# A change to a kernel

A Trainium2 kernel in raw Bass. Each change is traced through the code before it is run; then its result is given, and at the end why.

## The inputs

From the reference program:

~~~python
kernel_name = 'mk_xattn_ffn_d1_seqx_r4_45d182'
~~~

The reference program's inputs, by name, type and shape:

~~~text
x: float32 [32, 128, 256]
ctx_2048: float32 [32, 128, 512]
mask_BxS2_fk1: float32 [32, 128]
L0_xattn_W_src: float32 [512, 512]
L0_xattn_b_src: float32 [512]
L0_xattn_W_tgt: float32 [256, 256]
L0_xattn_b_tgt: float32 [256]
L0_xattn_W_out: float32 [256, 512]
L0_xattn_b_out: float32 [256]
L0_ffn_w1_w: float32 [1024, 256]
L0_ffn_w1_s: float32 [1024]
L0_ffn_w2_w: float32 [1024, 256]
L0_ffn_w2_s: float32 [1024]
L0_ffn_h1_w: float32 [1024, 1024]
L0_ffn_h1_s: float32 [1024]
L0_ffn_h2_w: float32 [1024, 1024]
L0_ffn_h2_s: float32 [1024]
L0_ffn_w3_w: float32 [256, 1024]
L0_ffn_w3_s: float32 [256]
~~~

## The kernel

This version passes the check below. Parts that the changes do not touch are left out, as marked.

~~~python
import numpy as np
import concourse.bass as bass
from concourse import mybir
from contextlib import ExitStack
F32, F32R, I32 = mybir.dt.float32, mybir.dt.float32r, mybir.dt.int32
U16, BF16 = mybir.dt.uint16, mybir.dt.bfloat16
ALU, ACT, AX = mybir.AluOpType, mybir.ActivationFunctionType, mybir.AxisListType
P = 128
B, D, DC, HID = 32, 256, 512, 1024
HEADS, DH = 8, 32
NB = 2
T = NB * P
TILES = B // NB
KD, KC, KH = D // P, DC // P, HID // P
ROWS = P // DH
SCALE = 1.0 / float(np.sqrt(DH))
EPS = 1e-5
CH = 1024
CHUNKS = 2 * KD + 2 * KH + KH * D // CH
EARLY = 2 * KD
WARM = 10
PAD = 8
MASKED = -3.0e38
# ... lines 24 to 30 stand in the diff
    gate_done=4, up_done=4, sil_ready=8, g_ready=8, mid_done=8, gelu_ready=16,
    hi_ready=12, h_ready=12, out_done=2, scaled=1, y_ready=2, stored=16,
)
def program(nc, x, ctxT, mask_row, mask_col, wsT, wvT, wtT, woT, b_cols, b_v, b_out, w1T, w2T, h1T, h2T,
            w3T, s_cols, s3, out):
    st = ExitStack()
    with st:
        def sb(name, shape, dt=F32):
            return st.enter_context(nc.sbuf_tensor(name, shape, dt))
# ... lines 40 to 48 left out
        WK, WV = sb("WK", [P, KC, D]), sb("WV", [P, KC, D])
        WQ, WO = sb("WQ", [P, KD, D]), sb("WO", [P, 2 * KD, D])
        bcols = sb("bcols", [P, 2 * KD])
        scols = sb("scols", [P, 4 * KH])
        bv_bc, bo_bc, s3_bc = sb("bv_bc", [P, D]), sb("bo_bc", [P, D]), sb("s3_bc", [P, D])
        ident = sb("ident", [P, P])
        neg_half = sb("neg_half", [P, NB])
        act_set = sb("act_set", [P, 1])
        low_bits, low_most, most = sb("low_bits", [P, CHUNKS]), sb("low_most", [P, 2]), sb("most", [1, 2])
        look_out = sb("look_out", [P, 2, CH], BF16)
        flag = sb("flag", [1, 2], I32)
        x_in, xb, cT = sb("x_in", [P, NB, D]), sb("xb", [P, NB, D]), sb("cT", [P, KC, T])
        mrow, mcol, mbias = sb("mrow", [P, T]), sb("mcol", [P, NB]), sb("mbias", [P, T])
# ... lines 62 to 65 left out
        xn, xnT, xnO = sb("xn", [P, NB, D]), sb("xnT", [P, KD, T]), sb("xnO", [P, KD, T])
        kT, qT = sb("kT", [P, KD, T]), sb("qT", [P, KD, T])
        vb, v = sb("vb", [P, NB, D]), sb("v", [P, NB, D])
# ... lines 69 to 83 left out
        cT_1 = tile1_home[:, 0:KC, :]
        x_in_1 = tile1_home[:, KC:KC + NB * D // T, :]
        mrow_1 = mrow_home[:, 0, :]
        def cT_of(a):
            return cT_1 if isinstance(a, int) and a == 1 else cT[:]
        def x_of(a):
            return x_in_1 if isinstance(a, int) and a == 1 else x_in[:]
        def mrow_of(a):
            return mrow_1 if isinstance(a, int) and a == 1 else mrow[:]
        F = [st.enter_context(nc.psum_tensor(f"F{i}", [P, 2, T], F32)) for i in range(2)]
        G = [st.enter_context(nc.psum_tensor(f"G{i}", [P, 2 * T], F32)) for i in range(2)]
# ... lines 95 to 103 stand in the diff
            return G[0][:].rearrange("p (h t) -> p h t", h=2), G[1][:].rearrange("p (h t) -> p h t", h=2)
        def sem(name):
            return st.enter_context(nc.semaphore(name))
# ... lines 107 to 109 left out
        ctx_loaded_1 = sem("ctx_loaded_1")
        mrow_loaded = sem("mrow_loaded")
        mrow_loaded_1 = sem("mrow_loaded_1")
        mcol_loaded = sem("mcol_loaded")
# ... lines 114 to 120 left out
        xt_done = sem("xt_done")
        k_done = sem("k_done")
        q_done = sem("q_done")
        v_done = sem("v_done")
        xnT_ready = sem("xnT_ready")
        xnO_ready = sem("xnO_ready")
        kT_ready = sem("kT_ready")
        qT_ready = sem("qT_ready")
        vb_ready = sem("vb_ready")
        v_ready = sem("v_ready")
        scores_done = sem("scores_done")
        masked = sem("masked")
# ... lines 133 to 136 left out
        probs_ready = sem("probs_ready")
        pt_done = sem("pt_done")
        ptA_ready = sem("ptA_ready")
        ptV_ready = sem("ptV_ready")
# ... lines 141 to 146 left out
        x1_ready = sem("x1_ready")
# ... lines 148 to 156 left out
        sil_ready = sem("sil_ready")
        g_ready = sem("g_ready")
# ... lines 159 to 161 left out
        h_ready = sem("h_ready")
# ... lines 163 to 166 left out
        consts_ready = sem("consts_ready")
        act_set_ready = sem("act_set_ready")
        wk_loaded = sem("wk_loaded")
        wq_loaded = sem("wq_loaded")
        wv_loaded = sem("wv_loaded")
        wo_loaded = sem("wo_loaded")
        bias_loaded = sem("bias_loaded")
        bv_loaded = sem("bv_loaded")
        bo_loaded = sem("bo_loaded")
        scales_loaded = sem("scales_loaded")
        s3_loaded = sem("s3_loaded")
        chunk_loaded = [sem(f"chunk_loaded{n}") for n in range(CHUNKS)]
        chunk_cast = sem("chunk_cast")
# ... lines 180 to 185 stand in the diff
        stats_seen = sem("stats_seen")
        def at(name, tile, k):
            value = tile * PER[name] + k
            return max(value, 0) if isinstance(value, int) else value
        big = ((w1T, W1_raw, W1), (w2T, W2_raw, W2), (h1T, H1_raw, H1), (h2T, H2_raw, H2), (w3T, W3_raw, W3))
# ... lines 191 to 198 stand in the diff
            else:
                engine.wait_ge(x_loaded, 16 if isinstance(a, int) and a == 0 else at("x_loaded", a - 1, 16))
        def wait_ctx(engine, a):
            if isinstance(a, int) and a == 1:
                engine.wait_ge(ctx_loaded_1, 16)
            else:
                engine.wait_ge(ctx_loaded, 16 if isinstance(a, int) and a == 0 else at("ctx_loaded", a - 1, 16))
        def wait_mrow(engine, a):
            if isinstance(a, int) and a == 1:
# ... lines 208 to 210 left out
        def low_halves(n):
            return chunks[n][1].bitcast(U16).rearrange("p k (m two) -> p (k m) two", two=2)[:, :, 0]
        block = st.enter_context(nc.Block())
        @block.sync
        def _(sp):
# ... lines 216 to 218 left out
            def load_mask_row(m):
                last = 0 if isinstance(m, int) and m == 2 else m - 1
# ... lines 221 to 244 left out
            def tile(f, a, m):
# ... lines 246 to 248 left out
                if a is not None:
                    turn_p(a, 0)
                    turn_p(a, 1)
                if m is not None:
# ... lines 253 to 255 left out
            def load_chunks(ns):
                for n in ns:
# ... lines 258 to 280 stand in the diff
            load_mask_row(2)
# ... lines 282 to 305 stand in the diff
                tile(i, i + 1, i + 3)
            tile(TILES - 3, TILES - 2, None)
# ... lines 308 to 312 left out
        def _(pe):
            mm = nc.tensor.matmul
# ... lines 315 to 370 stand in the diff
                                     kT[rows, c, j * P:(j + 1) * P], start=True, stop=True)
# ... lines 372 to 378 stand in the diff
                    ins.then_inc(pt_done, 1)
            def attend_0(j):
                pe.wait_ge(v_ready, at("v_ready", 0, 2))
                pe.wait_ge(ptA_ready, j + 1)
                pe.wait_ge(ptV_ready, j + 1)
                for c in range(KD):
                    for r in range(ROWS):
                        h = c * ROWS + r
                        ins = mm(tail_banks[j][r * DH:(r + 1) * DH, c * P:(c + 1) * P], v[:, j, h * DH:(h + 1) * DH],
                                 pr[j][:, r, c, :], start=True, stop=True)
                ins.then_inc(av_done, 1)
            def out_proj_x_0(j):
                pe.wait_ge(xnO_ready, at("xnO_ready", 0, 1))
                pe.wait_ge(wo_loaded, 16)
# ... lines 393 to 399 stand in the diff
                pe.wait_ge(upd_ready, at("upd_ready", 0, j + 1))
                for k in range(KD):
                    ins = mm(o_banks[j][:, 0:D], upd[:, j, k, :], WO[:, KD + k, :], start=False, stop=k == KD - 1)
                ins.then_inc(o_done, 1)
            def transpose_x2_0(j):
                pe.wait_ge(xn2_ready, at("xn2_ready", 0, j + 1))
                for c in range(KD):
                    ins = nc.tensor.transpose(tail_banks[j][:, c * P:(c + 1) * P], xn2[:, j, c * P:(c + 1) * P], ident[:])
                ins.then_inc(x2t_done, 1)
            def attend(a):
                pe.wait_ge(v_ready, at("v_ready", a, 2))
# ... lines 411 to 414 left out
                for j in range(NB):
                    pe.wait_ge(p_loaded[j], at("p_loaded", a - 1, 64))
                    for c in range(KD):
                        for r in range(ROWS):
                            h = c * ROWS + r
                            to = G[0][r * DH:(r + 1) * DH, (j * KD + c) * P:(j * KD + c + 1) * P]
                            ins = mm(to.rearrange("p (t b) -> p t b", t=ROWS), v[:, j, h * DH:(h + 1) * DH],
# ... lines 422 to 437 left out
            def transpose_x2(a):
                pe.wait_ge(xn2_ready, at("xn2_ready", a, 2))
                pe.wait_ge(upd_ready, at("upd_ready", a, 2))
                for j in range(NB):
                    for c in range(KD):
                        ins = nc.tensor.transpose(G[0][:, c * T + j * P:c * T + (j + 1) * P],
                                                  xn2[:, j, c * P:(c + 1) * P], ident[:])
                ins.then_inc(x2t_done, 2)
            def part_product(bank, W, k, cols, part, first, last, general):
                if general:
                    return mm(bank, W[1][:, k, cols], part[:, k, :].bitcast(F32), start=first, stop=last)
                return mm(bank, W[0][:, k, cols], part[:, k, :], start=first, stop=last)
            def ffn_group(bank, W, cols, hi, lo, general, ready=None):
                kk = W[0].shape[1]
                for k in range(kk):
                    if ready is not None:
                        ready(k)
                    part_product(bank, W, k, cols, hi, k == 0, False, general)
                    ins = part_product(bank, W, k, cols, lo, False, k == kk - 1, general)
                return ins
# ... lines 458 to 464 stand in the diff
                elif q > 1:
                    pe.wait_ge(sil_ready, at("sil_ready", f, 2 * q - 2))
                for h in range(2):
                    cols = slice((2 * q + h) * P, (2 * q + h + 1) * P)
                    ins = ffn_group(gate_bank[:, h, :], (W1, W1_raw), cols, x2h, x2l, general)
# ... lines 470 to 475 stand in the diff
                    pe.wait_ge(g_ready, at("g_ready", f, 2 * q - 2))
                for h in range(2):
                    cols = slice((2 * q + h) * P, (2 * q + h + 1) * P)
                    ins = ffn_group(up_bank[:, h, :], (W2, W2_raw), cols, x2h, x2l, general)
                ins.then_inc(up_done, 1)
            def middle(f, q, half, general):
                W, hi, lo = ((H1, H1_raw), hAh, hAl) if q < 8 else ((H2, H2_raw), hBh, hBl)
                if half == 0 and q in (4, 8) and isinstance(f, int) and f == 0:
                    pe.wait_ge(chunk_cast, EARLY + (q // 4) * KH)
                if half == 0 and q == 4:
                    pe.wait_ge(sil_ready, at("sil_ready", f, KH))
# ... lines 487 to 494 left out
                ins = ffn_group(F[q % 2][:, half, :], W, slice(m * P, (m + 1) * P), hi, lo, general, ready)
                if half:
                    ins.then_inc(mid_done, 1)
            def ffn_out(f, general):
                if isinstance(f, int) and f == 0:
                    pe.wait_ge(chunk_cast, CHUNKS)
                for j, ks in ((0, range(6)), (1, range(6)), (0, (6, 7)), (1, (6, 7))):
                    if ks[0] == 0:
                        pe.wait_ge(gelu_ready, at("gelu_ready", f, 14 + 2 * j))
                    for k in ks:
                        if j == 0 and k % 2 == 0:
                            pe.wait_ge(h_ready, at("h_ready", f, 8 + k // 2 + 1))
                        for q, h in enumerate((hAh, hAl)):
                            first, last = k == 0 and q == 0, k == KH - 1 and q == 1
                            lhsT = h[:, k, j * P:(j + 1) * P]
                            if general:
                                ins = mm(F[j][:, 0, :], lhsT.bitcast(F32), W3_raw[:, k, :], start=first, stop=last)
                            else:
                                ins = mm(F[j][:, 0, :], lhsT, W3[:, k, :], start=first, stop=last)
                    if ks[-1] == KH - 1:
                        ins.then_inc(out_done, 1)
            def gates_part(f, a, n, general):
                first = isinstance(f, int) and f == 0
                if a is not None and not first:
# ... lines 519 to 527 stand in the diff
                    project_k(n, 0)
                    project_k(n, 1)
                    project_q(n)
                    project_v(n)
            def middle_part(f, a, general):
                for q in range(4, 12):
                    for half in range(2):
                        if a is not None and (q, half) == (8, 0):
                            attend(a)
                            out_proj(a)
                        if a is not None and (q, half) == (10, 0):
                            transpose_x2(a)
                        middle(f, q, half, general)
                ffn_out(f, general)
# ... lines 542 to 558 stand in the diff
                with pe.Fori(1, TILES - 2) as i:
                    gates_part(i, i + 1, i + 2, general)
                    middle_part(i, i + 1, general)
                gates_part(TILES - 2, TILES - 1, None, general)
                middle_part(TILES - 2, TILES - 1, general)
                gates_part(TILES - 1, None, None, general)
                middle_part(TILES - 1, None, general)
# ... lines 566 to 600 stand in the diff
                act.wait_ge(mid_done, at("mid_done", f, q - 3))
                for m in (0, 1):
                    col = KH + 2 * q + m
                    fn(g[:, q % 2, m, :], F[q % 2][:, m, :], ACT.Gelu,
                       scale=scols[:, col:col + 1]).then_inc(gelu_ready, 1)
            def copy_xnT(a):
# ... lines 607 to 613 stand in the diff
                fn(xnO[:], xnT[:], ACT.Copy).then_inc(xnO_ready, 1)
            def exps(a, j):
                act.wait_ge(negmax_ready, at("negmax_ready", a, j + 1))
                for r in range(ROWS):
                    for c in range(KD):
                        h = r * KD + c
                        ins = fn(pr[j][:, r, c, :], pr[j][:, r, c, :], ACT.Exp, bias=nmx[:, j, h:h + 1],
                                 scale=SCALE, accum_out=den[:, j, h:h + 1])
                ins.then_inc(exp_ready, 1)
            def scale_v(a):
                act.wait_ge(vb_ready, at("vb_ready", a, 1))
                act.wait_ge(mcol_loaded, at("mcol_loaded", a, 16))
                act.wait_ge(av_done, at("av_done", a - 1, 2))
                for j in range(NB):
                    fn(v[:, j, :], vb[:, j, :], ACT.Copy, scale=mcol[:, j:j + 1]).then_inc(v_ready, 1)
# ... lines 629 to 631 left out
            def copy_upd_0(j):
                act.wait_ge(av_done, at("av_done", 0, j + 1))
                fn(upd[:, j].rearrange("p c t -> p (c t)"), tail_banks[j][:, 0:KD * P], ACT.Copy).then_inc(upd_ready, 1)
# ... lines 635 to 642 left out
            def x2_hi(a):
                act.wait_ge(x2t_done, at("x2t_done", a, 2))
                act.wait_ge(up_done, at("up_done", a - 1, 4))
                fn(x2h[:].rearrange("p c t -> p (c t)"), G[0][:], ACT.Copy).then_inc(x2hi_ready, 2)
            def look(ns):
                for n in ns:
                    act.wait_ge(chunk_loaded[n], 16)
                    looked = on_act.index(n)
                    act.wait_ge(act_looked, max(looked - 1, 0))
                    fn(look_out[:, looked % 2, :], low_halves(n), ACT.Copy,
                       accum_out=low_bits[:, n:n + 1]).then_inc(act_looked, 1)
            def tile(f, a, n):
                first = isinstance(f, int) and f == 0
# ... lines 656 to 671 stand in the diff
                        copy_upd(a)
                        if n is not None:
                            scale_v(n)
                    if n is not None and q == 8:
                        keep_xnT(n)
                    if a is not None and q == 9:
                        x2_hi(a)
            act.wait_ge(consts_ready, 2)
# ... lines 680 to 698 stand in the diff
            tile(TILES - 2, TILES - 1, None)
            tile(TILES - 1, None, None)
        @block.vector
        def _(dve):
            V = nc.vector
            def keep_residual(f):
                dve.wait_ge(x1_ready, at("x1_ready", f, 2))
                dve.wait_ge(y_ready, at("y_ready", f - 1, 2))
                V.tensor_copy(res[:], x1[:]).then_inc(res_ready, 1)
            def ln1_stats(a):
# ... lines 709 to 713 left out
                for j in range(NB):
                    V.bn_aggr(mv1[:, j, :], st1[:, j, :]).then_inc(stats1, 1)
                dve.wait_ge(stats1, at("stats1", a, 4))
                V.tensor_scalar_add(ve1[:], mv1[:, :, 1], EPS).then_inc(veps1, 1)
            def ln1_apply(a):
                dve.wait_ge(rstd1, at("rstd1", a, 1))
                dve.wait_ge(xt_done, at("xt_done", a - 1, 1))
                for j in range(NB):
                    V.tensor_scalar(xn[:, j, :], x_of(a)[:, j, :], mv1[:, j, 0:1], rs1[:, j:j + 1],
                                        ALU.subtract, ALU.mult).then_inc(xn_ready, 1)
            def mask_bias(a):
# ... lines 725 to 734 stand in the diff
                dve.wait_ge(q_done, at("q_done", a, 1))
# ... lines 736 to 742 stand in the diff
                dve.wait_ge(v_ready, at("v_ready", a - 1, 2))
# ... lines 744 to 749 stand in the diff
                dve.wait_ge(mask_bias_ready, at("mask_bias_ready", a, 1))
                bias = mbias[:, j * P:(j + 1) * P].unsqueeze(1).unsqueeze(1).broadcast_to([P, ROWS, KD, P])
                V.tensor_tensor(pr[j][:], S[:, :, j, :, :], bias, ALU.add).then_inc(masked, 1)
            def row_max(a, j):
                dve.wait_ge(masked, at("masked", a, j + 1))
                V.tensor_reduce(mx[:, j, :], pr[j][:].rearrange("p r c s -> p (r c) s"),
                                AX.X, ALU.max).then_inc(max_ready, 1)
                dve.wait_ge(max_ready, at("max_ready", a, j + 1))
                dve.wait_ge(exp_ready, at("exp_ready", a - 1, j + 1))
                V.tensor_scalar_mul(nmx[:, j, :], mx[:, j, :], -SCALE).then_inc(negmax_ready, 1)
# ... lines 760 to 818 left out
            def gate_times_up(f, q):
                _, up_bank = gate_banks(q)
                dve.wait_ge(up_done, at("up_done", f, q + 1))
                dve.wait_ge(h_ready, at("h_ready", f, max(q - 1, 0)))
                for p in (2 * q, 2 * q + 1):
                    dve.wait_ge(sil_ready, at("sil_ready", f, p + 1))
                    V.scalar_tensor_tensor(g[:, q % 2, p % 2, :], up_bank[:, p % 2, :], scols[:, KH + p:KH + p + 1],
                                               sil[:, p % 4, :], ALU.mult, ALU.mult).then_inc(g_ready, 1)
            def split(f, q):
                hi, lo = ((hAh, hAl), (hBh, hBl), (hAh, hAl))[q // 4]
                pair = slice(2 * (q % 4), 2 * (q % 4) + 2)
                if q < 4:
                    dve.wait_ge(g_ready, at("g_ready", f, 2 * q + 2))
                    dve.wait_ge(out_done, at("out_done", f - 1, 2))
                elif q < 8:
                    dve.wait_ge(gelu_ready, at("gelu_ready", f, 2 * (q - 4) + 2))
                    dve.wait_ge(mid_done, at("mid_done", f - 1, 8))
                    if q == 4 and isinstance(f, int) and f == 0:
                        dve.wait_ge(xb_ready, at("xb_ready", 1, 2))
                else:
                    dve.wait_ge(gelu_ready, at("gelu_ready", f, 2 * (q - 4) + 2))
                    dve.wait_ge(mid_done, at("mid_done", f, 4))
                V.tensor_copy(hi[:, pair, :], g[:, q % 2, :, :]).then_inc(hi_ready, 1)
                dve.wait_ge(hi_ready, at("hi_ready", f, q + 1))
                V.tensor_tensor(lo[:, pair, :], g[:, q % 2, :, :], hi[:, pair, :].bitcast(F32),
                                ALU.subtract).then_inc(h_ready, 1)
            def scale_out(f, j):
                dve.wait_ge(out_done, at("out_done", f, j + 1))
                dve.wait_ge(stored[j], at("stored", f - 1, 16))
                V.tensor_tensor(y[:, j, :], F[j][:, 0, :], s3_bc[:], ALU.mult).then_inc(scaled[j], 1)
            def add_residual(f, j):
                dve.wait_ge(scaled[j], at("scaled", f, 1))
                V.tensor_tensor(y[:, j, :], y[:, j, :], res[:, j, :], ALU.add).then_inc(y_ready, 1)
            def look(n):
                dve.wait_ge(chunk_loaded[n], 16)
                V.tensor_reduce(low_bits[:, n:n + 1], low_halves(n), AX.X, ALU.max).then_inc(dve_looked, 1)
# ... lines 855 to 911 stand in the diff
                    turn_blocks(a, 0)
                    normalise(a, 1)
                    turn_blocks(a, 1)
                for q in range(4, 8):
                    split(f, q)
                if a is not None:
                    residual_ln2_stats(a)
                    ln2_apply(a)
                split(f, 8)
                split(f, 9)
                if a is not None:
                    x2_lo(a)
                split(f, 10)
                if m is not None:
                    ln1_stats(m)
                    ln1_apply(m)
                split(f, 11)
# ... lines 929 to 931 left out
                add_residual(f, 1)
            ln1_stats(0)
# ... lines 934 to 965 stand in the diff
            with dve.Fori(1, TILES - 3) as i:
                tile(i, i + 1, i + 2, i + 3)
# ... lines 968 to 971 left out
        def _(pool):
            Gp = nc.gpsimd
            def inverse_std1(a):
                pool.wait_ge(veps1, at("veps1", a, 1))
                Gp.tensor_tensor(rs1[:], ve1[:], neg_half[:], ALU.pow).then_inc(rstd1, 1)
            def add_bias(a):
                wait_x(pool, a)
                pool.wait_ge(x1_ready, at("x1_ready", a - 1, 2))
                pool.wait_ge(bo_loaded, 16)
                for j in range(NB):
                    Gp.tensor_tensor(xb[:, j, :], x_of(a)[:, j, :], bo_bc[:], ALU.add).then_inc(xb_ready, 1)
            def inverse_std2(a):
                pool.wait_ge(veps2, at("veps2", a, 2))
                Gp.tensor_tensor(rs2[:], ve2[:], neg_half[:], ALU.pow).then_inc(rstd2, 2)
            def inverse_std2_0(j):
                pool.wait_ge(veps2, at("veps2", 0, j + 1))
                Gp.tensor_tensor(rs2[:, j:j + 1], ve2[:, j:j + 1], neg_half[:, 0:1], ALU.pow).then_inc(rstd2, 1)
# ... lines 989 to 997 stand in the diff
            def tile(a, n, m):
                inverse_std2(a)
                if n is not None:
                    add_bias(n)
                if m is not None:
                    inverse_std1(m)
            pool.memset(ident[:], 0.0).then_inc(consts_ready, 1)
            pool.memset(neg_half[:], -0.5).then_inc(consts_ready, 1)
            pool.wait_ge(consts_ready, 2)
            pool.affine_select(out=ident[:], in_=ident[:], compare_op=ALU.not_equal, fill=1.0, base=0,
                               pattern=[[-1, P]], channel_multiplier=1).then_inc(consts_ready, 1)
            inverse_std1(0)
# ... lines 1010 to 1029 stand in the diff
                tile(a, a + 1, a + 2)
            tile(TILES - 2, TILES - 1, None)
# ... lines 1032 to 1058 left out
    ins = [nc.dram_tensor(n, a.shape, mybir.dt.from_np(a.dtype), kind="ExternalInput").ap() for n, a in arrays.items()]
# ... lines 1060 to 1063 left out
~~~

## The check

Each version is built for the chip and then run in the instruction-level simulator with its race detector on. The run must end, and the outputs must be finite and agree with the reference within bounds. A version can fail by a data race, a semaphore race, a deadlock, NaN or inf, wrong values, a read of memory that it has not written, or a refusal by the build. The simulator fills memory that was never written with NaN and refuses most reads of bytes that still belong to an earlier tile.

## Change 1, to the kernel above

~~~diff
--- before.py
+++ after.py
@@ -24,7 +24,7 @@
 PER = dict(
     x_loaded=16, ctx_loaded=16, mrow_loaded=16, mcol_loaded=16,
     xn_ready=2, mask_bias_ready=1, stats1=4, veps1=1, rstd1=1, xb_ready=2, res_ready=1,
-    xt_done=1, k_done=1, q_done=1, v_done=1, xnT_ready=1, xnO_ready=1, kT_ready=2, qT_ready=2, vb_ready=1, v_ready=2,
+    xt_done=1, k_done=2, q_done=1, v_done=1, xnT_ready=1, xnO_ready=1, kT_ready=2, qT_ready=2, vb_ready=1, v_ready=2,
     scores_done=1, masked=2, max_ready=2, negmax_ready=2, exp_ready=2, recip=2, probs_ready=2,
     pb_ready=2, p_written=16, p_loaded=64, av_done=2, upd_ready=2,
     o_done=2, x1_ready=2, stats2=4, veps2=2, rstd2=2, xn2_ready=2, x2t_done=2, x2hi_ready=2, x2_ready=2,
@@ -95,9 +95,17 @@
         S = st.enter_context(nc.psum_tensor("S", [P, ROWS, NB, KD, P], F32))
         def s_bank(r):
             return S[:, r].rearrange("p j c s -> p (j c s)")
-        p_banks = [[F[c][:].rearrange("p h t -> p (h t)") for c in range(KD)], [s_bank(0), s_bank(1)]]
+        def f_bank(i):
+            return F[i][:].rearrange("p h t -> p (h t)")
+        p_banks = [[s_bank(0), s_bank(1)], [f_bank(0), f_bank(1)]]
         tail_banks = [s_bank(2), s_bank(3)]
-        o_banks = [G[0], G[1]]
+        o_banks = [G[0][:], s_bank(0)]
+        def xt_bank(a):
+            return f_bank(0) if isinstance(a, int) and a == 1 else G[0][:]
+        def q_bank(a):
+            return f_bank(1) if isinstance(a, int) and a == 1 else G[0][:]
+        def v_bank(a):
+            return f_bank(0) if isinstance(a, int) and a == 0 else G[1][:]
         def gate_banks(q):
             if q % 2:
                 return F[0][:], F[1][:]
@@ -180,6 +188,8 @@
         raw_loaded = sem("raw_loaded")
         act_looked = sem("act_looked")
         dve_looked = sem("dve_looked")
+        pool_looked = sem("pool_looked")
+        bv_masked = sem("bv_masked")
         counted = sem("counted")
         low_summed = sem("low_summed")
         flag_ready = sem("flag_ready")
@@ -191,8 +201,9 @@
         chunks = [(src[:, k:k + CH // W.shape[2], :], raw[:, k:k + CH // W.shape[2], :], W[:, k:k + CH // W.shape[2], :])
                   for src, raw, W in big for k in range(0, W.shape[1], CH // W.shape[2])]
         assert len(chunks) == CHUNKS
-        on_act = [0, 1, 2, 4, 5, 6, 8, 9, 10, 12, 13, 14, 15, 16]
-        on_dve = [3, 7, 11, 17, 18, 19, 20, 21]
+        on_act = [0, 1, 2, 3, 4, 5, 8, 9, 10, 11, 12, 13, 14, 15, 16]
+        on_dve = [6, 7, 17, 18, 20]
+        on_pool = [19, 21]
         def wait_x(engine, a):
             if isinstance(a, int) and a == 1:
                 engine.wait_ge(x_loaded_1, 16)
@@ -258,23 +269,23 @@
                     src, raw, _ = chunks[n]
                     sp.dma_start(raw, src).then_inc(chunk_loaded[n], 16)
             sp.dma_start(x_in[:], x[0]).then_inc(x_loaded, 16)
+            sp.dma_start(WQ[:], wtT).then_inc(wq_loaded, 16)
             sp.dma_start(cT[:], ctxT[0]).then_inc(ctx_loaded, 16)
             sp.dma_start(WK[:], wsT).then_inc(wk_loaded, 16)
             sp.dma_start(mrow[:], mask_row[0:1].broadcast_to([P, T])).then_inc(mrow_loaded, 16)
             sp.dma_start(bcols[:], b_cols).then_inc(bias_loaded, 16)
-            sp.dma_start(WQ[:], wtT).then_inc(wq_loaded, 16)
+            load_chunks(range(EARLY))
             sp.dma_start(WV[:], wvT).then_inc(wv_loaded, 16)
-            load_chunks(range(EARLY))
             sp.dma_start(bv_bc[:], b_v.broadcast_to([P, D])).then_inc(bv_loaded, 16)
             sp.dma_start(mcol[:], mask_col[0]).then_inc(mcol_loaded, 16)
+            sp.dma_start(cT_1.rearrange("p k t -> p (k t)"), ctxT[1]).then_inc(ctx_loaded_1, 16)
             sp.dma_start(x_in_1, x[1]).then_inc(x_loaded_1, 16)
-            sp.dma_start(cT_1.rearrange("p k t -> p (k t)"), ctxT[1]).then_inc(ctx_loaded_1, 16)
+            sp.dma_start(WO[:], woT).then_inc(wo_loaded, 16)
             sp.dma_start(bo_bc[:], b_out.broadcast_to([P, D])).then_inc(bo_loaded, 16)
-            sp.dma_start(WO[:], woT).then_inc(wo_loaded, 16)
             sp.dma_start(mrow_1, mask_row[1:2].broadcast_to([P, T])).then_inc(mrow_loaded_1, 16)
             load_chunks(range(EARLY, EARLY + 4))
+            sp.dma_start(scols[:], s_cols).then_inc(scales_loaded, 16)
             load_x(2)
-            sp.dma_start(scols[:], s_cols).then_inc(scales_loaded, 16)
             load_chunks(range(EARLY + 4, EARLY + KH))
             sp.wait_ge(v_done, at("v_done", 0, 1))
             sp.dma_start(cT[:], ctxT[2]).then_inc(ctx_loaded, 16)
@@ -282,24 +293,24 @@
             load_chunks(range(EARLY + KH, CHUNKS))
             sp.dma_start(s3_bc[:], s3.broadcast_to([P, D])).then_inc(s3_loaded, 16)
             sp.wait_ge(flag_ready, 1)
-            early_low_bits = sp.value_load(flag[0:1, 0:1], min_val=0, max_val=1)
-            with sp.If(early_low_bits):
+            early_exact = sp.value_load(flag[0:1, 0:1], min_val=0, max_val=1)
+            with sp.If(early_exact):
+                sp.sem_inc(raw_loaded, 32)
+            with sp.Else():
                 sp.wait_ge(chunk_cast, EARLY)
                 for src, raw, _ in big[:2]:
                     sp.dma_start(raw[:], src).then_inc(raw_loaded, 16)
-            with sp.Else():
-                sp.sem_inc(raw_loaded, 32)
             load_mask_col(1)
             sp.wait_ge(flag_ready, 2)
-            has_low_bits = sp.value_load(flag[0:1, 1:2], min_val=0, max_val=1)
-            with sp.If(has_low_bits):
+            all_exact = sp.value_load(flag[0:1, 1:2], min_val=0, max_val=1)
+            with sp.If(all_exact):
+                sp.sem_inc(raw_loaded, 80)
+            with sp.Else():
                 sp.wait_ge(chunk_cast, CHUNKS)
                 sp.wait_ge(up_done, at("up_done", 0, 4))
                 sp.wait_ge(raw_loaded, 32)
                 for src, raw, _ in big:
                     sp.dma_start(raw[:], src).then_inc(raw_loaded, 16)
-            with sp.Else():
-                sp.sem_inc(raw_loaded, 80)
             load_mask_col(2)
             tile(0, 1, 3)
             with sp.Fori(1, TILES - 3) as i:
@@ -315,56 +326,57 @@
             def transposes_x(a):
                 pe.wait_ge(xn_ready, at("xn_ready", a, 2))
                 if isinstance(a, int) and a == 1:
-                    pe.wait_ge(x1_ready, at("x1_ready", 0, 1))
+                    pe.wait_ge(ptA_ready, 2)
                 elif not isinstance(a, int) or a > 1:
-                    pe.wait_ge(sil_ready, at("sil_ready", a - 2, KH))
+                    pe.wait_ge(sil_ready, at("sil_ready", a - 2, KH - 2))
                 for j in range(NB):
                     for c in range(KD):
-                        ins = nc.tensor.transpose(G[0][:, c * T + j * P:c * T + (j + 1) * P],
+                        ins = nc.tensor.transpose(xt_bank(a)[:, c * T + j * P:c * T + (j + 1) * P],
                                                   xn[:, j, c * P:(c + 1) * P], ident[:])
                 ins.then_inc(xt_done, 1)
             def project_k(a, c):
                 pe.wait_ge(wk_loaded, 16)
                 wait_ctx(pe, a)
                 if isinstance(a, int) and a == 1:
-                    pe.wait_ge(x1_ready, at("x1_ready", 0, 2))
+                    pe.wait_ge(kT_ready, at("kT_ready", 0, 2))
                 elif not isinstance(a, int) or a > 1:
-                    pe.wait_ge(g_ready, at("g_ready", a - 2, KH))
+                    pe.wait_ge(g_ready, at("g_ready", a - 2, KH - 2))
                     if isinstance(a, int) and a == 2:
                         pe.wait_ge(vb_ready, at("vb_ready", 1, 1))
                 for k in range(KC):
                     ins = mm(G[1][:, c * T:(c + 1) * T], WK[:, k, c * P:(c + 1) * P], cT_of(a)[:, k, :],
                              start=k == 0, stop=k == KC - 1)
-                if c == KD - 1:
-                    ins.then_inc(k_done, 1)
+                ins.then_inc(k_done, 1)
             def project_q(a):
                 pe.wait_ge(xnT_ready, at("xnT_ready", a, 1))
                 pe.wait_ge(wq_loaded, 16)
                 if isinstance(a, int) and a == 1:
-                    pe.wait_ge(sil_ready, at("sil_ready", 0, KH))
+                    pe.wait_ge(ptV_ready, 2)
                 for c in range(KD):
                     for k in range(KD):
-                        ins = mm(G[0][:, c * T:(c + 1) * T], WQ[:, k, c * P:(c + 1) * P], xnT[:, k, :],
+                        ins = mm(q_bank(a)[:, c * T:(c + 1) * T], WQ[:, k, c * P:(c + 1) * P], xnT[:, k, :],
                                  start=k == 0, stop=k == KD - 1)
                 ins.then_inc(q_done, 1)
             def project_v(a):
                 pe.wait_ge(wv_loaded, 16)
-                pe.wait_ge(kT_ready, at("kT_ready", a, 2))
+                wait_ctx(pe, a)
+                if not isinstance(a, int) or a > 0:
+                    pe.wait_ge(kT_ready, at("kT_ready", a, 2))
                 if isinstance(a, int) and a == 1:
-                    pe.wait_ge(g_ready, at("g_ready", 0, KH))
+                    pe.wait_ge(g_ready, at("g_ready", 0, KH - 2))
                 for j in range(NB):
                     for k in range(KC):
-                        ins = mm(G[1][:, j * D:(j + 1) * D], cT_of(a)[:, k, j * P:(j + 1) * P], WV[:, k, :],
+                        ins = mm(v_bank(a)[:, j * D:(j + 1) * D], cT_of(a)[:, k, j * P:(j + 1) * P], WV[:, k, :],
                                  start=k == 0, stop=k == KC - 1)
                 ins.then_inc(v_done, 1)
             def scores(a):
-                pe.wait_ge(kT_ready, at("kT_ready", a, 2))
                 pe.wait_ge(qT_ready, at("qT_ready", a, 2))
                 pe.wait_ge(masked, at("masked", a - 1, 2))
                 if isinstance(a, int) and a == 1:
                     pe.wait_ge(x2_ready, at("x2_ready", 0, 2))
-                for j in range(NB):
-                    for c in range(KD):
+                for c in range(KD):
+                    pe.wait_ge(kT_ready, at("kT_ready", a, c + 1))
+                    for j in range(NB):
                         for r in range(ROWS):
                             rows = slice(r * DH, (r + 1) * DH)
                             ins = mm(S[:, r, j, c, :], qT[rows, c, j * P:(j + 1) * P],
@@ -372,7 +384,10 @@
                 ins.then_inc(scores_done, 1)
             def transpose_p_0(j):
                 pe.wait_ge(probs_ready, at("probs_ready", 0, j + 1))
-                pe.wait_ge(masked, at("masked", 0, 2))
+                if j == 0:
+                    pe.wait_ge(masked, at("masked", 0, 2))
+                else:
+                    pe.wait_ge(v_ready, at("v_ready", 0, 2))
                 for c in range(KD):
                     for r in range(ROWS):
                         ins = nc.tensor.transpose(p_banks[j][c][:, r * P:(r + 1) * P], pr[j][:, r, c, :], ident[:])
@@ -393,7 +408,7 @@
                 if j == 0:
                     pe.wait_ge(qT_ready, at("qT_ready", 0, 2))
                 else:
-                    pe.wait_ge(vb_ready, at("vb_ready", 0, 1))
+                    pe.wait_ge(ptA_ready, 1)
                 for k in range(KD):
                     mm(o_banks[j][:, 0:D], xnO[:, k, j * P:(j + 1) * P], WO[:, k, :], start=k == 0, stop=False)
             def out_proj_u_0(j):
@@ -458,7 +473,7 @@
             def gate_up(f, q, general):
                 gate_bank, up_bank = gate_banks(q)
                 pe.wait_ge(x2_ready, at("x2_ready", f, 2))
-                if q == 0 and isinstance(f, int) and f == 0:
+                if q == 1 and isinstance(f, int) and f == 0:
                     pe.wait_ge(xnT_ready, at("xnT_ready", 1, 1))
                 elif q == 1:
                     pe.wait_ge(scaled[0], at("scaled", f - 1, 1))
@@ -470,6 +485,8 @@
                 ins.then_inc(gate_done, 1)
                 if q == 0 and isinstance(f, int) and f == 0:
                     pe.wait_ge(kT_ready, at("kT_ready", 1, 2))
+                elif q == 1 and isinstance(f, int) and f == 0:
+                    pe.wait_ge(qT_ready, at("qT_ready", 1, 2))
                 elif q == 1:
                     pe.wait_ge(scaled[1], at("scaled", f - 1, 1))
                 elif q > 1:
@@ -519,9 +536,9 @@
                     scores(a)
                 for q in range(4):
                     gate_up(f, q, general)
+                    if first and q == 0:
+                        scores(1)
                 if first:
-                    project_q(1)
-                    scores(1)
                     project_v(1)
                 if n is not None:
                     transposes_x(n)
@@ -542,17 +559,17 @@
             def first_gates(general):
                 transpose_p_0(0)
                 out_proj_x_0(0)
+                attend_0(0)
                 out_proj_x_0(1)
                 transpose_p_0(1)
-                attend_0(0)
+                out_proj_u_0(0)
                 attend_0(1)
-                out_proj_u_0(0)
                 out_proj_u_0(1)
                 transposes_x(1)
-                project_k(1, 0)
+                project_k(1, 1)
                 transpose_x2_0(0)
                 transpose_x2_0(1)
-                project_k(1, 1)
+                project_q(1)
                 gates_part(0, 1, 2, general)
             def tiles(general):
                 middle_part(0, 1, general)
@@ -566,35 +583,41 @@
             pe.wait_ge(consts_ready, 3)
             for _ in range(WARM):
                 mm(F[0][:, 0, 0:P], ident[:], ident[:], start=True, stop=True)
+            transposes_x(0)
+            project_q(0)
             project_k(0, 0)
-            transposes_x(0)
             project_k(0, 1)
-            project_q(0)
             scores(0)
             project_v(0)
+            project_k(1, 0)
             pe.wait_ge(flag_ready, 1)
-            early_low_bits = pe.value_load(flag[0:1, 0:1], min_val=0, max_val=1)
-            with pe.If(early_low_bits):
+            early_exact = pe.value_load(flag[0:1, 0:1], min_val=0, max_val=1)
+            with pe.If(early_exact):
+                pe.wait_ge(chunk_cast, EARLY)
+                first_gates(False)
+                pe.wait_ge(flag_ready, 2)
+                all_exact = pe.value_load(flag[0:1, 1:2], min_val=0, max_val=1)
+                with pe.If(all_exact):
+                    tiles(False)
+                with pe.Else():
+                    pe.wait_ge(raw_loaded, 112)
+                    tiles(True)
+            with pe.Else():
                 pe.wait_ge(raw_loaded, 32)
                 first_gates(True)
-            with pe.Else():
-                pe.wait_ge(chunk_cast, EARLY)
-                first_gates(False)
-            pe.wait_ge(flag_ready, 2)
-            has_low_bits = pe.value_load(flag[0:1, 1:2], min_val=0, max_val=1)
-            with pe.If(has_low_bits):
                 pe.wait_ge(raw_loaded, 112)
                 tiles(True)
-            with pe.Else():
-                tiles(False)
         @block.scalar
         def _(act):
             fn = nc.scalar.activation
             def silu(f, q):
                 gate_bank, _ = gate_banks(q)
                 for p in (2 * q, 2 * q + 1):
-                    act.wait_ge(g_ready, at("g_ready", f, max(p - 3, 0)))
+                    if not isinstance(f, int):
+                        act.wait_ge(g_ready, at("g_ready", f, max(p - 3, 0)))
                     act.wait_ge(gate_done, at("gate_done", f, q + 1))
+                    if isinstance(f, int) and (f or p > 3):
+                        act.wait_ge(g_ready, at("g_ready", f, max(p - 3, 0)))
                     fn(sil[:, p % 4, :], gate_bank[:, p % 2, :], ACT.Silu, scale=scols[:, p:p + 1]).then_inc(sil_ready, 1)
             def gelu(f, q):
                 act.wait_ge(h_ready, at("h_ready", f, q - 1))
@@ -607,7 +630,7 @@
                 act.wait_ge(xt_done, at("xt_done", a, 1))
                 act.wait_ge(q_done, at("q_done", a - 1, 1))
                 act.wait_ge(xnO_ready, at("xnO_ready", a - 1, 1))
-                fn(xnT[:].rearrange("p c t -> p (c t)"), G[0][:], ACT.Copy).then_inc(xnT_ready, 1)
+                fn(xnT[:].rearrange("p c t -> p (c t)"), xt_bank(a), ACT.Copy).then_inc(xnT_ready, 1)
             def keep_xnT(a):
                 act.wait_ge(xnT_ready, at("xnT_ready", a, 1))
                 act.wait_ge(o_done, at("o_done", a - 1, 2))
@@ -656,16 +679,18 @@
                 for q in range(4):
                     silu(f, q)
                     if first:
-                        look(on_act[6 + 2 * q:8 + 2 * q])
-                if not first and n is not None:
+                        look(on_act[6 + q:7 + q])
+                if first:
+                    look(on_act[10:12])
+                if n is not None:
                     copy_xnT(n)
+                if first:
+                    look(on_act[12:15])
                 if a is not None:
                     exps(a, 0)
                     exps(a, 1)
                 if first:
                     scale_v(1)
-                    keep_xnT(1)
-                    copy_xnT(2)
                 for q in range(4, 12):
                     gelu(f, q)
                     if a is not None and q == 7:
@@ -680,19 +705,20 @@
             fn(act_set[:], neg_half[:, 0:1], ACT.Exp).then_inc(act_set_ready, 1)
             copy_xnT(0)
             keep_xnT(0)
-            look(on_act[:3])
+            look(on_act[:4])
             exps(0, 0)
             exps(0, 1)
             copy_pT_0(0)
-            scale_v(0)
+            copy_upd_0(0)
             copy_pT_0(1)
-            copy_upd_0(0)
             copy_upd_0(1)
-            look(on_act[3:6])
+            look(on_act[4:5])
             copy_xnT(1)
+            keep_xnT(1)
+            act.wait_ge(scales_loaded, 16)
             x2_hi_0(0)
             x2_hi_0(1)
-            act.wait_ge(scales_loaded, 16)
+            look(on_act[5:6])
             tile(0, 1, 2)
             with act.Fori(1, TILES - 2) as i:
                 tile(i, i + 1, i + 2)
@@ -725,10 +751,10 @@
                 wait_mrow(dve, a)
                 V.tensor_scalar(mbias[:], mrow_of(a), 0.0, MASKED, ALU.is_equal, ALU.mult).then_inc(mask_bias_ready, 1)
             def bias_mask_k(a):
-                dve.wait_ge(k_done, at("k_done", a, 1))
                 wait_mrow(dve, a)
                 dve.wait_ge(scores_done, at("scores_done", a - 1, 1))
                 for c in range(KD):
+                    dve.wait_ge(k_done, at("k_done", a, c + 1))
                     V.scalar_tensor_tensor(kT[:, c, :], G[1][:, c * T:(c + 1) * T], bcols[:, c:c + 1],
                                            mrow_of(a), ALU.add, ALU.mult).then_inc(kT_ready, 1)
             def bias_mask_q(a):
@@ -736,7 +762,7 @@
                 wait_mrow(dve, a)
                 dve.wait_ge(scores_done, at("scores_done", a - 1, 1))
                 for c in range(KD):
-                    V.scalar_tensor_tensor(qT[:, c, :], G[0][:, c * T:(c + 1) * T], bcols[:, KD + c:KD + c + 1],
+                    V.scalar_tensor_tensor(qT[:, c, :], q_bank(a)[:, c * T:(c + 1) * T], bcols[:, KD + c:KD + c + 1],
                                            mrow_of(a), ALU.add, ALU.mult).then_inc(qT_ready, 1)
             def bias_v(a):
                 dve.wait_ge(v_done, at("v_done", a, 1))
@@ -744,6 +770,12 @@
                 dve.wait_ge(bv_loaded, 16)
                 V.tensor_tensor(vb[:], G[1][:].rearrange("p (j n) -> p j n", j=NB),
                                     bv_bc[:].unsqueeze(1).broadcast_to([P, NB, D]), ALU.add).then_inc(vb_ready, 1)
+            def bias_v_0():
+                dve.wait_ge(v_done, at("v_done", 0, 1))
+                dve.wait_ge(bv_masked, 2)
+                for j in range(NB):
+                    V.scalar_tensor_tensor(v[:, j, :], v_bank(0)[:, j * D:(j + 1) * D], mcol[:, j:j + 1], vb[:, j, :],
+                                           ALU.mult, ALU.add).then_inc(v_ready, 1)
             def mask_scores(a, j):
                 dve.wait_ge(scores_done, at("scores_done", a, 1))
                 dve.wait_ge(av_done, at("av_done", a - 1, 2))
@@ -855,57 +887,53 @@
             def count_low_bits(i, last):
                 dve.wait_ge(act_looked, sum(n < last for n in on_act))
                 dve.wait_ge(dve_looked, sum(n < last for n in on_dve))
+                dve.wait_ge(pool_looked, sum(n < last for n in on_pool))
                 V.tensor_reduce(low_most[:, i:i + 1], low_bits[:, 0:last], AX.X, ALU.max).then_inc(counted, 1)
             def raise_flag(i):
                 dve.wait_ge(low_summed, i + 1)
-                V.tensor_scalar_min(flag[:, i:i + 1], most[:, i:i + 1], 1.0).then_inc(flag_ready, 1)
+                V.tensor_scalar(flag[:, i:i + 1], most[:, i:i + 1], 0.0, 1.0, ALU.is_equal, ALU.mult).then_inc(flag_ready, 1)
             def tile(f, a, n, m):
                 first = isinstance(f, int) and f == 0
                 keep_residual(f)
                 if a is not None and not first:
                     mask_scores(a, 0)
+                gate_times_up(f, 0)
+                if first:
+                    mask_scores(1, 0)
+                split(f, 0)
                 if first:
                     ln1_stats(2)
-                gate_times_up(f, 0)
-                split(f, 0)
                 gate_times_up(f, 1)
                 split(f, 1)
                 gate_times_up(f, 2)
-                if a is not None and not first:
+                if a is not None:
                     row_max(a, 0)
                 if first:
                     ln1_apply(2)
-                    look(17)
                 gate_times_up(f, 3)
                 split(f, 2)
-                if first:
-                    look(18)
                 split(f, 3)
                 if first:
-                    look(19)
-                    bias_mask_q(1)
-                    mask_scores(1, 0)
-                    row_max(1, 0)
+                    bias_v(1)
                 if a is not None:
                     mask_scores(a, 1)
                 if first:
                     row_max(1, 1)
-                    bias_v(1)
-                    for c in on_dve[6:]:
+                    for c in on_dve[2:]:
                         look(c)
                 if n is not None:
                     bias_mask_k(n)
                 if a is not None and not first:
                     row_max(a, 1)
+                if first:
+                    count_low_bits(1, CHUNKS)
                 if n is not None:
                     mask_bias(n)
                     bias_mask_q(n)
                 if first:
-                    count_low_bits(1, CHUNKS)
+                    raise_flag(1)
                 if a is not None:
                     normalise(a, 0)
-                if first:
-                    raise_flag(1)
                 if n is not None:
                     bias_v(n)
                 if a is not None:
@@ -934,32 +962,32 @@
             ln1_apply(0)
             mask_bias(0)
             dve.wait_ge(bias_loaded, 16)
+            bias_mask_q(0)
             bias_mask_k(0)
-            bias_mask_q(0)
             mask_scores(0, 0)
             row_max(0, 0)
+            count_low_bits(0, EARLY)
             mask_scores(0, 1)
+            raise_flag(0)
             row_max(0, 1)
-            look(3)
-            count_low_bits(0, EARLY)
-            bias_v(0)
-            raise_flag(0)
             normalise(0, 0)
+            bias_v_0()
             copy_pT_0(0)
             normalise(0, 1)
             ln1_stats(1)
             copy_pT_0(1)
             ln1_apply(1)
-            look(7)
             residual_ln2_stats_0(0)
             residual_ln2_stats_0(1)
-            mask_bias(1)
             ln2_apply_0(0)
             ln2_apply_0(1)
-            look(11)
             x2_lo_0(0)
             x2_lo_0(1)
             bias_mask_k(1)
+            look(on_dve[0])
+            bias_mask_q(1)
+            mask_bias(1)
+            look(on_dve[1])
             dve.wait_ge(scales_loaded, 16)
             dve.wait_ge(s3_loaded, 16)
             tile(0, 1, 2, 3)
@@ -989,9 +1017,17 @@
             def sum_low_bits(i):
                 pool.wait_ge(counted, i + 1)
                 Gp.tensor_reduce(most[:, i:i + 1], low_most[:, i:i + 1], AX.C, ALU.max).then_inc(low_summed, 1)
+            def mask_bv():
+                pool.wait_ge(bv_loaded, 16)
+                pool.wait_ge(mcol_loaded, 16)
+                for j in range(NB):
+                    Gp.tensor_scalar(vb[:, j, :], bv_bc[:], mcol[:, j:j + 1], None, ALU.mult).then_inc(bv_masked, 1)
+            def look(n):
+                pool.wait_ge(chunk_loaded[n], 16)
+                Gp.tensor_reduce(low_bits[0:1, n:n + 1], low_halves(n), AX.XYZWC, ALU.max).then_inc(pool_looked, 1)
             def cast(n):
                 _, raw, W = chunks[n]
-                for ns, looked in ((on_act, act_looked), (on_dve, dve_looked)):
+                for ns, looked in ((on_act, act_looked), (on_dve, dve_looked), (on_pool, pool_looked)):
                     if n in ns:
                         pool.wait_ge(looked, ns.index(n) + 1)
                 Gp.tensor_copy(W, raw).then_inc(chunk_cast, 1)
@@ -1010,20 +1046,23 @@
             for n in range(EARLY):
                 cast(n)
             sum_low_bits(0)
+            mask_bv()
+            pool.wait_ge(probs_ready, at("probs_ready", 0, 1))
             add_bias(0)
             inverse_std1(1)
             inverse_std2_0(0)
             inverse_std2_0(1)
-            for n in range(EARLY, EARLY + 4):
+            inverse_std1(2)
+            for n in on_pool:
+                look(n)
+            pool.wait_ge(h_ready, at("h_ready", 0, 3))
+            for n in range(EARLY, EARLY + 6):
                 cast(n)
-            inverse_std1(2)
-            for n in range(EARLY + 4, EARLY + KH):
+            sum_low_bits(1)
+            for n in range(EARLY + 6, EARLY + KH):
                 cast(n)
             add_bias(1)
-            for n in range(EARLY + KH, CHUNKS - 2):
-                cast(n)
-            sum_low_bits(1)
-            for n in range(CHUNKS - 2, CHUNKS):
+            for n in range(EARLY + KH, CHUNKS):
                 cast(n)
             tile(1, 2, 3)
             with pool.Fori(2, TILES - 2) as a:
~~~

### Trace

Step 1. The hunks in order.
- PER: `k_done` goes from 1 to 2.
- Banks: `p_banks`, `o_banks` are remapped. `xt_bank`, `q_bank`, `v_bank` are new and use F and G banks.
- Semaphores `pool_looked` and `bv_masked` are new.
- Look lists: 15 on ACT, 5 on DVE, 2 on Pool.
- SP: loads are reordered, and the flag branches are inverted.
- PE `transposes_x`, `project_k`, `project_q`, `project_v`, `scores`: new waits, new banks, loop c outside j.
- PE `transpose_p_0`, `out_proj_x_0`, `gate_up`: new waits.
- PE `gates_part`, `first_gates`, top level: new order, nested If.
- ACT `silu`, `copy_xnT`, `tile`, top level: waits moved, `scale_v(0)` dropped, looks reordered.
- DVE `bias_mask_k`, `bias_mask_q`: per-c wait and bank function. `bias_v_0` is new and writes `v`.
- DVE `count_low_bits`, `raise_flag`, `tile`, top level: a third wait, inverted flag, new order, `bias_v(0)` dropped.
- Pool `mask_bv`, `look`, `cast`, top level: `vb` and `low_bits[0:1, n]` written, order changed.

Step 2. k_done. `ins.then_inc(k_done, 1)` now fires for each c. Tile 0 gives 1, 2, and `bias_mask_k(0)` waits 1, 2. Tile 1 runs `project_k(1, 0)` before the flag and `project_k(1, 1)` in `first_gates`, giving 3, 4 against waits of 1*2+1 and 1*2+2. Tile 2 waits 5, 6. The counts match.

Step 3. Is G[1] free for the early `project_k(1, 0)`? v of tile 0 now goes to F[0] (`v_bank`), and the second o bank is `s_bank(0)`. The only earlier reader of G[1] is `bias_mask_k(0)`, closed by `pe.wait_ge(kT_ready, at("kT_ready", 0, 2))`.

Step 4. F[0] holds v(0), then probabilities of j=1, then x transposes of tile 1, then gate q=1. The waits are `v_ready` 2, `ptA_ready` 2, and `xnT_ready` at 2 in `gate_up` for q=1. F[1] holds probabilities, then q(1), then up q=1, with waits `ptV_ready` 2 and `qT_ready` 4. The bodies of `copy_pT_0` are left out, so which engine evacuates which c is not visible. The names A and V agree with these waits.

Step 5. S banks. `transpose_p_0(0)` waits `masked` 2 before writing `s_bank(0)` and `s_bank(1)`. `out_proj_x_0(1)` reuses `s_bank(0)` after `ptA_ready` 1. `scores(1)` waits `x2_ready` 2, which follows the x2 transposes and, through LN2, the x1 read of the o banks. The order holds on the printed lines.

Step 6. Flags. `is_equal` with 0 then times 1 gives 1 when no low bits exist, and all readers have swapped branches. Chunk counts: CHUNKS = 4+16+2 = 22 = 15+5+2, each index once.

Step 7. Pool `look` writes only partition 0: `low_bits[0:1, n:n + 1]`, for n = 19 and 21. `count_low_bits(1, CHUNKS)` reads `low_bits[:, 0:last]` on 128 partitions. Does anything fill partitions 1..127 of those columns? The Pool prologue memsets only `ident` and `neg_half`. The ACT and DVE looks write other columns. In the printed streams nobody writes them, so unwritten bytes would be read there if this instruction is reached. Whether it is reached depends on the order traced next.

Step 8. The removed v path. Before, `bias_v(0)` did `.then_inc(vb_ready, 1)` and `scale_v(0)` did two increments of `v_ready`. Now `bias_v_0` does `.then_inc(v_ready, 1)` twice, so `v_ready` reaches 2 and stays on count. `mask_bv` writes `vb` with `.then_inc(bv_masked, 1)` twice, and `bias_v_0` waits 2. Who replaces the tile-0 increment of `vb_ready`? The new lines contain none. The one printed increment is in `bias_v(a)`, now first called with a=1.

Step 9. Values of `vb_ready`. PER keeps `vb_ready=1`, and `at` returns tile*1+k. After `bias_v(1)` the semaphore holds 1. The waits for tile 1 are:
- ACT `scale_v(1)`: `act.wait_ge(vb_ready, at("vb_ready", a, 1))` = 2.
- PE `project_k(2, 0)`: `pe.wait_ge(vb_ready, at("vb_ready", 1, 1))` = 2.
`bias_v(1)` itself runs: `v_ready` ≥ 2 is met by `bias_v_0`, and `v_done` 2 comes from `project_v(1)`.

Step 10. Can `bias_v(2)` supply the second increment? In DVE `tile(0, 1, 2, 3)` the order is `bias_v(1)`, `mask_scores(1, 1)`, `row_max(1, 1)`, looks 17, 18, 20, `bias_mask_k(2)`, `row_max` skipped, `count_low_bits(1, CHUNKS)`, and much later `bias_v(n)`. `bias_mask_k(2)` waits `k_done` at 2*2+1 = 5. That fifth increment is the end of `project_k(2, 0)`, which PE cannot start while `vb_ready` is 1. PE holds at 2, DVE holds at `k_done` 5, and DVE is the only source of `vb_ready`. The cycle is closed. Even without it, `bias_v(2)` waits `v_ready` at 1*2+2 = 4, which only `scale_v(1)` on ACT raises, and that waits for `vb_ready` 2.

Step 11. Does the branch matter? Both the exact and the general branch call `first_gates`, which ends in `gates_part(0, 1, 2, general)`, so `project_k(2, 0)` is met either way. Input data cannot avoid it.

Step 12. Correction to step 7's reach. `count_low_bits(1, CHUNKS)` stands behind `bias_mask_k(2)` on the in-order DVE stream, so the partly unwritten `low_bits` is never read. `count_low_bits(0, EARLY)` reads columns 0..3, all filled by ACT (`on_act[:4]`) on full partitions.

Step 13. Anything that stops the run earlier? The prologue: PE `scores(0)` needs `qT_ready` 2 and `kT_ready` 1, 2, both supplied. Pool casts 0..3 and sums. DVE raises flag 0, then waits `bv_masked` after `normalise(0, 0)`, while Pool `mask_bv` precedes Pool's wait on `probs_ready`. Pool then does `inverse_std1(2)`, fed by `ln1_stats(2)` after `split(0, 0)`. `silu(0, ...)` for p up to 3 waits only for `gate_done`, and `scales_loaded` was awaited before. No earlier stall appears. `project_v(1)` waits `g_ready` 6, reached by `gate_times_up(0, 2)`, so G[1] is free. Pool's uint16 reduce over XYZWC into one fp32 element is SBUF only; the Trainium skill does not say whether the builder accepts that axis form, though it gives partition-axis reduction to this engine.

Step 14. Ranking. The missing tile-0 increment of `vb_ready` stops PE, DVE and ACT on every schedule, before the unwritten read of step 7. The omitted `copy_pT_0` lines leave a small chance of a bank race earlier. The forecast is a deadlock around `project_k(2, 0)`, `bias_mask_k(2)` and `scale_v(1)`.

Verdict before the run: it deadlocks (chance of passing: 3 in 100).

### Result

The version failed with a data race.

~~~text
PsumBankConflict: PSUM bank conflict (core 0): DVE READ(G1) and the earlier PE WRITE(G1) both use PSUM bank 3, partitions 0-31, and nothing orders them: the earlier instruction is PE instruction #26 and engine DVE is only synchronized with PE instructions through #22.
Prior Instruction I-331 :  PE Matmult out=[dt.float32@G1_set+256:[[512, 128], [1, 256]]] in=[dt.float32@cT_set+768:[[1024, 128], [1, 256]], dt.float32@WK_set+896:[[1024, 128], [1, 128]]] start_tensor_calc=False stop_tensor_calc=True tile_size=(128, 128) tile_position=(0, 0)  update:S[k_done]++1
Current Instruction I-6612 : DVE TensorScalarPtr wait:S[k_done]>=1 out=[dt.float32@kT_set:[[512, 128], [1, 256]]] in=[dt.float32@G1_set:[[512, 128], [1, 256]], dt.float32@bcols_set:[[4, 128], [1, 1]], dt.float32@mrow_set:[[256, 128], [1, 256]]] op0=AluOpType.add reverse0=False op1=AluOpType.mult reverse1=False apply_transpose=False is_tensor_scalar_addr=False is_scalar_tensor_tensor=True is_tensor_tensor_scan=False negate_second_output=False  update:S[kT_ready]++1
~~~

## Trying a fix

The message: DVE's `bias_mask_k(0)` for c=0, which waits `k_done` 1, reads G1 while PE #26 may still write G1+256; DVE knows PE only through #22. Four matmuls per half make #22 the end of `project_k(0, 0)` and #26 that of `project_k(0, 1)`. Other columns, same bank 3. The wait `at("k_done", a, c + 1)` set it off; DVE must wait for KD increments before its first read. Moving one half to another bank would disturb later uses of the banks. Steps 8 to 10 found a separate stop: tile 0 lost its `vb_ready` increment, so `mask_bv` supplies it. Step 7 found unwritten partitions of `low_bits` in columns 19 and 21; the Pool look must clear them first.

~~~diff
--- before.py
+++ after.py
@@ -191,4 +191,5 @@
         pool_looked = sem("pool_looked")
         bv_masked = sem("bv_masked")
+        low_cleared = sem("low_cleared")
         counted = sem("counted")
         low_summed = sem("low_summed")
@@ -755,5 +756,5 @@
                 dve.wait_ge(scores_done, at("scores_done", a - 1, 1))
                 for c in range(KD):
-                    dve.wait_ge(k_done, at("k_done", a, c + 1))
+                    dve.wait_ge(k_done, at("k_done", a, KD))
                     V.scalar_tensor_tensor(kT[:, c, :], G[1][:, c * T:(c + 1) * T], bcols[:, c:c + 1],
                                            mrow_of(a), ALU.add, ALU.mult).then_inc(kT_ready, 1)
@@ -773,5 +774,6 @@
             def bias_v_0():
                 dve.wait_ge(v_done, at("v_done", 0, 1))
-                dve.wait_ge(bv_masked, 2)
+                dve.wait_ge(bv_masked, 1)
+                dve.wait_ge(vb_ready, at("vb_ready", 0, 1))
                 for j in range(NB):
                     V.scalar_tensor_tensor(v[:, j, :], v_bank(0)[:, j * D:(j + 1) * D], mcol[:, j:j + 1], vb[:, j, :],
@@ -1022,7 +1024,10 @@
                 pool.wait_ge(mcol_loaded, 16)
                 for j in range(NB):
-                    Gp.tensor_scalar(vb[:, j, :], bv_bc[:], mcol[:, j:j + 1], None, ALU.mult).then_inc(bv_masked, 1)
+                    Gp.tensor_scalar(vb[:, j, :], bv_bc[:], mcol[:, j:j + 1], None,
+                                     ALU.mult).then_inc(vb_ready if j == NB - 1 else bv_masked, 1)
             def look(n):
                 pool.wait_ge(chunk_loaded[n], 16)
+                pool.memset(low_bits[:, n:n + 1], 0.0).then_inc(low_cleared, 1)
+                pool.wait_ge(low_cleared, on_pool.index(n) + 1)
                 Gp.tensor_reduce(low_bits[0:1, n:n + 1], low_halves(n), AX.XYZWC, ALU.max).then_inc(pool_looked, 1)
             def cast(n):
~~~

Both halves of G1 are finished at `k_done` 2, 4, 6, so the reported pair is ordered. `vb_ready` now reads 1 after `mask_bv` and 2 after `bias_v(1)`, which releases PE and ACT. The memset is waited for before the Pool reduce. The risks are bank use in the left-out `copy_pT_0` lines, later reuse of aliased buffers, and one more semaphore. No further fault is seen in the printed order, so passing is more likely than not. Chance of passing: 66 in 100.

The patched version passed the check.

The run confirms that the three mends together pass; none was run alone, and the patched version was not run on a chip. The `k_done` wait cures the bank conflict and leaves the new banks and looks in place. It gives up the overlap of the first half's masking with the second half's projection, so the per-c increment and the placing of the wait inside the loop no longer serve a purpose. The order around the left-out `copy_pT_0` lines rests on the passing run alone.

## Why change 1 failed

The deciding rule stands in the Trainium skill's PSUM page: two engines on one bank and quadrant collide even at disjoint columns, so their accesses must be ordered per bank and quadrant. Before the change `project_k` incremented only at `c == KD - 1`, so one wait covered both halves.

Two more rules apply. A wait that counts by tile from tile 0, as `at("vb_ready", a, 1)` does, needs every tile's increment, tile 0's included. A reduce over 128 partitions needs all of them written.

On a chip an overlap raises `PSUM_COLLISION`, and by the same page the read mostly returns wrong data.

The trace in hindsight. The counts of step 2 are right, but it closed with "The counts match" without asking what PE writes next. `G[1][:, c * T:(c + 1) * T]` with the declaration `[P, 2 * T]` shows two halves of one 2 KiB bank. Step 3 checked `G[1]` only against earlier users, and step 13 looked for earlier stalls, not overlaps. Step 14 then looked for an earlier bank race only in the omitted `copy_pT_0` lines, while the conflict was visible in `project_k` and `bias_mask_k`. Its forecast of a deadlock, and the verdict, were therefore wrong about how this run fails.

The cycle of steps 8 to 11 stands on the printed lines but was not run, since the conflict stopped the simulator first. The patched version lacks it: the last instruction of `mask_bv` raises `vb_ready`, and `bias_v_0` waits for it. The unwritten partitions of step 7 are gone too, through the memset in the Pool `look`. Step 12 rightly kept that read behind the stall.

To carry over. When one completion signal is split into per-slice signals, check whether the slices share a PSUM bank and quadrant: a reader on another engine, released by the first slice, can meet the producer's writes to the next, even at disjoint columns, unless something else orders them. Matching semaphore counts do not answer that.
